# Layer-0 attention: spreading the sync queue's quad reloads and DRAM zeroing over the duo loop

A Trainium2 kernel in raw Bass, reviewed for correctness before it was run.

## The reference

~~~python
import numpy as np
import jax
import jax.numpy as jnp
def _softmax(x, axis=-1):
    return jax.nn.softmax(x, axis=axis)
def _gelu(x):
    return jax.nn.gelu(x, approximate=True)
def _silu(x):
    return jax.nn.silu(x)
def _sigmoid(x):
    return jax.nn.sigmoid(x)
def _layernorm(x, axis=-1, eps=1e-05):
    m = jnp.mean(x, axis=axis, keepdims=True)
    v = jnp.var(x, axis=axis, keepdims=True)
    return (x - m) / jnp.sqrt(v + eps)
def _scatter_add(tgt, idx, src, axis=0):
    return tgt.at[idx].add(src)
def _segment_sum(src, seg, n):
    return jax.ops.segment_sum(src, seg, n)
kernel_name = 'mk_recurrent_d2_jaxref_r8_fc92ab'
def setup_inputs(seed: int=0):
    np.random.seed(seed)
    _w = jnp.asarray
    def _L0_attn_setup():
        import jax, jax.numpy as jnp
        import numpy as np
        B, N, D, H = (2, 256, 128, 16)
        HD = D // H
        SCALING = (D / H) ** 0.5
        EPS = 1e-05
        key = jax.random.key(seed)
        k1, k2, k3 = jax.random.split(key, 3)
        return {'z': jax.random.normal(k1, (B, N, D), dtype=jnp.float32), 'ln_scale': jnp.ones((D,), dtype=jnp.float32), 'ln_bias': jnp.zeros((D,), dtype=jnp.float32), 'w_qkv': jax.random.normal(k2, (D, 3 * D), dtype=jnp.float32) * D ** (-0.5), 'w_proj': jax.random.normal(k3, (D, D), dtype=jnp.float32) * D ** (-0.5), 'b_proj': jnp.zeros((D,), dtype=jnp.float32)}
    _L0_attn_in = _L0_attn_setup()
    def _L0_ffn_setup():
        import jax, jax.numpy as jnp
        import numpy as np
        DIM = 128
        def _reference_tuple_inner(x, W_r, W_k, W_v, mu_r, mu_k):
            B, T, C = x.shape
            x_prev = jnp.concatenate([jnp.zeros((B, 1, C), x.dtype), x[:, :-1, :]], axis=1)
            xr = mu_r * x + (1.0 - mu_r) * x_prev
            xk = mu_k * x + (1.0 - mu_k) * x_prev
            r = jax.nn.sigmoid(jnp.einsum('btc,dc->btd', xr, W_r))
            k = jnp.einsum('btc,dc->btd', xk, W_k)
            k_act = jnp.square(jax.nn.relu(k))
            out = r * jnp.einsum('btc,dc->btd', k_act, W_v)
            new_state = x[:, -1, :]
            return (out, new_state)
        key = jax.random.key(seed)
        ks = jax.random.split(key, 6)
        B, T, C = (8, 256, DIM)
        x = jax.random.normal(ks[0], (B, T, C), dtype=jnp.float32)
        s = 1.0 / np.sqrt(C)
        W_r = jax.random.uniform(ks[1], (C, C), jnp.float32, -s, s)
        W_k = jax.random.uniform(ks[2], (C, C), jnp.float32, -s, s)
        W_v = jax.random.uniform(ks[3], (C, C), jnp.float32, -s, s)
        mu_r = jax.random.uniform(ks[4], (C,), jnp.float32)
        mu_k = jax.random.uniform(ks[5], (C,), jnp.float32)
        return {'x': x, 'W_r': W_r, 'W_k': W_k, 'W_v': W_v, 'mu_r': mu_r, 'mu_k': mu_k}
    _L0_ffn_in = _L0_ffn_setup()
    def _L1_attn_setup():
        import jax, jax.numpy as jnp
        import numpy as np
        N_HEAD = 16
        N_LANDMARKS = 64
        N_ITER = 6
        def _landmarks(t, nL):
            B, nh, T, hs = t.shape
            return t.reshape(B, nh, nL, T // nL, hs).mean(axis=3)
        def _iterative_inv(K, n_iter=N_ITER):
            I = jnp.eye(K.shape[-1], dtype=K.dtype)
            denom = jnp.max(jnp.sum(K, axis=-2), axis=-1)[..., None, None]
            V = K.swapaxes(-1, -2) / denom
            for _ in range(n_iter):
                KV = K @ V
                V = 0.25 * V @ (13.0 * I - KV @ (15.0 * I - KV @ (7.0 * I - KV)))
            return V
        key = jax.random.key(seed)
        k1, k2, k3 = jax.random.split(key, 3)
        B, T, C = (4, 512, 128)
        x = jax.random.normal(k1, (B, T, C), dtype=jnp.float32)
        W_attn = jax.random.normal(k2, (C, 3 * C), dtype=jnp.float32) * (1.0 / np.sqrt(C))
        W_proj = jax.random.normal(k3, (C, C), dtype=jnp.float32) * (1.0 / np.sqrt(C))
        return {'x': x, 'W_attn': W_attn, 'W_proj': W_proj}
    _L1_attn_in = _L1_attn_setup()
    def _L1_ffn_setup():
        import jax, jax.numpy as jnp
        import numpy as np
        E = 8
        K = 2
        CAP_RATIO = 1.05
        key = jax.random.key(seed)
        ks = jax.random.split(key, 4)
        B, S, D, H = (2, 256, 128, 512)
        x = jax.random.normal(ks[0], (B, S, D), jnp.float32)
        Wg = jax.random.normal(ks[1], (E, D), jnp.float32) * 0.02
        W1 = jax.random.normal(ks[2], (E, D, H), jnp.float32) * 0.02
        b1 = jnp.zeros((E, H), jnp.float32)
        W2 = jax.random.normal(ks[3], (E, H, D), jnp.float32) * 0.02
        b2 = jnp.zeros((E, D), jnp.float32)
        return {'x': x, 'Wg': Wg, 'W1': W1, 'b1': b1, 'W2': W2, 'b2': b2}
    _L1_ffn_in = _L1_ffn_setup()
    _d = {'L0_attn_z': _L0_attn_in['z'], 'L0_attn_ln_scale': _L0_attn_in['ln_scale'], 'L0_attn_ln_bias': _L0_attn_in['ln_bias'], 'L0_attn_w_qkv': _L0_attn_in['w_qkv'], 'L0_attn_w_proj': _L0_attn_in['w_proj'], 'L0_attn_b_proj': _L0_attn_in['b_proj'], 'L0_ffn_W_r': _L0_ffn_in['W_r'], 'L0_ffn_W_k': _L0_ffn_in['W_k'], 'L0_ffn_W_v': _L0_ffn_in['W_v'], 'L0_ffn_mu_r': _L0_ffn_in['mu_r'], 'L0_ffn_mu_k': _L0_ffn_in['mu_k'], 'L1_attn_W_attn': _L1_attn_in['W_attn'], 'L1_attn_W_proj': _L1_attn_in['W_proj'], 'L1_ffn_Wg': _L1_ffn_in['Wg'], 'L1_ffn_W1': _L1_ffn_in['W1'], 'L1_ffn_b1': _L1_ffn_in['b1'], 'L1_ffn_W2': _L1_ffn_in['W2'], 'L1_ffn_b2': _L1_ffn_in['b2']}
    _x0 = _d['L0_attn_z']
    _d['L0_attn_z'] = jax.random.normal(jax.random.fold_in(jax.random.key(seed), 1), (4, 1024, 128), dtype=_x0.dtype)
    del _x0
    return _d
def reference(L0_attn_z, L0_attn_ln_scale, L0_attn_ln_bias, L0_attn_w_qkv, L0_attn_w_proj, L0_attn_b_proj, L0_ffn_W_r, L0_ffn_W_k, L0_ffn_W_v, L0_ffn_mu_r, L0_ffn_mu_k, L1_attn_W_attn, L1_attn_W_proj, L1_ffn_Wg, L1_ffn_W1, L1_ffn_b1, L1_ffn_W2, L1_ffn_b2):
    def _L0_attn_ref(z, ln_scale, ln_bias, w_qkv, w_proj, b_proj):
        import jax, jax.numpy as jnp
        import numpy as np
        B, N, D, H = (2, 256, 128, 16)
        HD = D // H
        SCALING = (D / H) ** 0.5
        EPS = 1e-05
        b, n, d = z.shape
        mu = jnp.mean(z, axis=-1, keepdims=True)
        var = jnp.mean(jnp.square(z - mu), axis=-1, keepdims=True)
        zn = (z - mu) / jnp.sqrt(var + EPS) * ln_scale + ln_bias
        qkv = zn @ w_qkv
        qkv5 = qkv.reshape(b, n, H, HD, 3)
        q = jnp.transpose(qkv5[..., 0], (0, 2, 1, 3))
        k = jnp.transpose(qkv5[..., 1], (0, 2, 1, 3))
        v = jnp.transpose(qkv5[..., 2], (0, 2, 1, 3))
        scores = jnp.einsum('bhqd,bhkd->bhqk', q, k) / SCALING
        att = jax.nn.softmax(scores, axis=-1)
        out = jnp.einsum('bhal,bhlv->bhav', att, v)
        out = jnp.transpose(out, (0, 2, 1, 3)).reshape(b, n, d)
        out = out @ w_proj + b_proj
        return z + out
    def _L0_ffn_ref(x, W_r, W_k, W_v, mu_r, mu_k):
        import jax, jax.numpy as jnp
        import numpy as np
        DIM = 128
        def _reference_tuple_inner(x, W_r, W_k, W_v, mu_r, mu_k):
            B, T, C = x.shape
            x_prev = jnp.concatenate([jnp.zeros((B, 1, C), x.dtype), x[:, :-1, :]], axis=1)
            xr = mu_r * x + (1.0 - mu_r) * x_prev
            xk = mu_k * x + (1.0 - mu_k) * x_prev
            r = jax.nn.sigmoid(jnp.einsum('btc,dc->btd', xr, W_r))
            k = jnp.einsum('btc,dc->btd', xk, W_k)
            k_act = jnp.square(jax.nn.relu(k))
            out = r * jnp.einsum('btc,dc->btd', k_act, W_v)
            new_state = x[:, -1, :]
            return (out, new_state)
        return _reference_tuple_inner(x, W_r, W_k, W_v, mu_r, mu_k)[0]
    def _L1_attn_ref(x, W_attn, W_proj):
        import jax, jax.numpy as jnp
        import numpy as np
        N_HEAD = 16
        N_LANDMARKS = 64
        N_ITER = 6
        def _landmarks(t, nL):
            B, nh, T, hs = t.shape
            return t.reshape(B, nh, nL, T // nL, hs).mean(axis=3)
        def _iterative_inv(K, n_iter=N_ITER):
            I = jnp.eye(K.shape[-1], dtype=K.dtype)
            denom = jnp.max(jnp.sum(K, axis=-2), axis=-1)[..., None, None]
            V = K.swapaxes(-1, -2) / denom
            for _ in range(n_iter):
                KV = K @ V
                V = 0.25 * V @ (13.0 * I - KV @ (15.0 * I - KV @ (7.0 * I - KV)))
            return V
        B, T, C = x.shape
        nh, nL = (N_HEAD, N_LANDMARKS)
        hs = C // nh
        qkv = x @ W_attn
        q, k, v = jnp.split(qkv, 3, axis=-1)
        def heads(t):
            return t.reshape(B, T, nh, hs).transpose(0, 2, 1, 3)
        q, k, v = (heads(q), heads(k), heads(v))
        q_l = _landmarks(q, nL)
        k_l = _landmarks(k, nL)
        L = jax.nn.softmax(jnp.einsum('bhtd,bhld->bhtl', q, k_l), axis=-1)
        P = _iterative_inv(jax.nn.softmax(jnp.einsum('bhld,bhmd->bhlm', q_l, k_l), axis=-1))
        N = jax.nn.softmax(jnp.einsum('bhld,bhtd->bhlt', q_l, k), axis=-1)
        y = L @ (P @ (N @ v))
        y = y.transpose(0, 2, 1, 3).reshape(B, T, C)
        return y @ W_proj
    def _L1_ffn_ref(x, Wg, W1, b1, W2, b2):
        import jax, jax.numpy as jnp
        import numpy as np
        E = 8
        K = 2
        CAP_RATIO = 1.05
        B, S, D = x.shape
        T = B * S
        xf = x.reshape(T, D)
        gates = jax.nn.softmax(xf @ Wg.T, axis=-1)
        topw, topi = jax.lax.top_k(gates, K)
        C = int(round(K * T * CAP_RATIO / E))
        e_ord = topi.T.reshape(-1)
        tok_ord = jnp.tile(jnp.arange(T), K)
        oh = jax.nn.one_hot(e_ord, E, dtype=jnp.int32)
        cnt = jnp.take_along_axis(jnp.cumsum(oh, 0) - oh, e_ord[:, None], 1)[:, 0]
        within = cnt < C
        pos = jnp.where(within, cnt, C)
        x_disp = xf[tok_ord]
        buf = jnp.zeros((E, C + 1, D), xf.dtype).at[e_ord, pos].add(x_disp)[:, :C]
        h = jax.nn.gelu(jnp.einsum('ecd,edh->ech', buf, W1) + b1[:, None, :], approximate=False)
        y = jnp.einsum('ech,ehd->ecd', h, W2) + b2[:, None, :]
        y_ord = y[e_ord, jnp.minimum(pos, C - 1)] * within[:, None].astype(y.dtype)
        y_tk = y_ord.reshape(K, T, D).transpose(1, 0, 2)
        cw = topw * within.reshape(K, T).T.astype(topw.dtype)
        out = jnp.einsum('tk,tkd->td', cw, y_tk)
        return out.reshape(B, S, D)
    x = L0_attn_z
    xn = _layernorm(x, axis=-1)
    s = _L0_attn_ref(xn, L0_attn_ln_scale, L0_attn_ln_bias, L0_attn_w_qkv, L0_attn_w_proj, L0_attn_b_proj)
    g = _silu(_L0_ffn_ref(xn, L0_ffn_W_r, L0_ffn_W_k, L0_ffn_W_v, L0_ffn_mu_r, L0_ffn_mu_k))
    x = x + s * g
    xn = _layernorm(x, axis=-1)
    s = _L1_attn_ref(xn, L1_attn_W_attn, L1_attn_W_proj)
    g = _silu(_L1_ffn_ref(xn, L1_ffn_Wg, L1_ffn_W1, L1_ffn_b1, L1_ffn_W2, L1_ffn_b2))
    x = x + s * g
    return x
_drawn_inputs = setup_inputs
def setup_inputs(seed=0):
    import zlib
    import numpy as np
    out = dict(_drawn_inputs(seed))
    spreads = {'L0_attn_ln_scale': (1.0, 0.6),
     'L0_attn_ln_bias': (0.0, 0.8),
     'L0_attn_b_proj': (0.0, 0.8),
     'L1_ffn_b1': (0.0, 0.8),
     'L1_ffn_b2': (0.0, 0.8)}
    factors = {'L0_attn_w_qkv': 8.0,
     'L0_attn_w_proj': 8.0,
     'L0_ffn_W_r': 6.143,
     'L0_ffn_mu_r': 8.0,
     'L1_attn_W_attn': 8.0,
     'L1_attn_W_proj': 8.0,
     'L1_ffn_Wg': 8.0,
     'L1_ffn_W1': 8.0,
     'L1_ffn_W2': 8.0}
    for name, (base, spread) in spreads.items():
        noise = np.random.default_rng([zlib.crc32(name.encode()), seed]).standard_normal(out[name].shape)
        drawn = base * np.exp(spread * noise) if base else spread * noise
        out[name] = jnp.asarray(drawn.astype(out[name].dtype))
    for name, factor in factors.items():
        out[name] = (out[name] * factor).astype(out[name].dtype)
    return out
~~~

## The kernel before

This version passed the check below.

Parts that the change does not touch are left out, as marked.

~~~python
import concourse.bass as bass
from concourse import mybir
from contextlib import ExitStack
F32 = mybir.dt.float32
BF16 = mybir.dt.bfloat16
I32 = mybir.dt.int32
ALU = mybir.AluOpType
ACT = mybir.ActivationFunctionType
AX = mybir.AxisListType
P = 128
B, T, D, H, HD = 4, 1024, 128, 16, 8
NT = B * T // P
TB = T // P
EPS = 1e-5
ATT_SCALE = float(HD) ** -0.5
NPART = 3
ROWS = NPART * NPART * HD
KROWS = 96
XROWS = ROWS + NPART
HQ = 4
QUADS = B * H // HQ
LM = 64
PAIRS = H // 2
NPAIR = B * PAIRS
E, TOPK = 8, 2
CAP = int(round(TOPK * B * T * 1.05 / E))
ENTRIES = TOPK * B * T
XT = -(-CAP // P)
LASTROWS = CAP - (XT - 1) * P
HID = 512
HC = HID // P
ROW = D + 2
BANK = 512
# ... lines 34 to 48 left out
def make(nc, ctx, ins):
# ... lines 50 to 53 left out
    g.sb = lambda name, shape, dt=F32: ctx.enter_context(nc.sbuf_tensor(name, shape, dt))
    sems = {}
    def sem(name):
        if name not in sems:
            sems[name] = nc.alloc_semaphore(name=name)
# ... lines 59 to 64 left out
    def release():
        while cleared:
            nc.release_semaphore(cleared.pop())
    g.sem, g.clear, g.release = sem, clear, release
    g.dram = lambda name, shape, dt=F32: nc.dram_tensor(name, shape, dt, kind="Internal").ap()
    g.ps = ctx.enter_context(nc.psum_tensor("psum", [P, 8 * BANK], F32))
    g.bank = lambda k, n=1: g.ps[:, k * BANK:(k + n) * BANK]
    g.X = g.sb("x_res", [P, NT, D])
    g.XNW = g.sb("x_norm", [P, NT, ROW])
    g.XN = g.XNW[:, :, 0:D]
    g.G = g.sb("gate_or_attn", [P, NT, D])
    g.ident = g.sb("ident", [P, P])
    g.wqkv0 = g.sb("wqkv0", [P, 3, P])
    g.wproj0 = g.sb("wproj0", [P, P])
    g.wr2 = [g.sb(f"wr{i}", [P, P]) for i in range(2)]
    g.wk2 = [g.sb(f"wk{i}", [P, P]) for i in range(2)]
    g.wvT = g.sb("wvT", [P, P])
    g.wqkv1 = g.sb("wqkv1", [P, 3 * P])
    g.wproj1 = g.sb("wproj1", [P, P])
    g.wgT = g.sb("wgT", [P, E])
    g.b1T = g.sb("b1T", [P, E * HC])
    g.cols = g.sb("cols", [P, 8])
    g.bproj = g.sb("bproj", [P, P])
    g.eps_pow = g.sb("eps_pow", [P, TB])
    g.mask4 = g.sb("mask4", [P, 4])
    g.headmask = g.sb("headmask", [P, H])
    g.q_ops = g.dram("q_ops", [QUADS, HQ, NPART, HD, T], BF16)
    g.k_ops = g.dram("k_ops", [QUADS, HQ, 2 * NPART - 1, HD, T], BF16)
    g.v_ops = g.dram("v_ops", [QUADS, P, HQ, TB * 2 * HD])
    g.av_out = g.dram("av_out", [QUADS, HQ, 2 * HD, T])
    g.x_disp = g.dram("x_disp", [E * CAP + ENTRIES, ROW])
    g.y_tok = g.dram("y_tok", [ENTRIES + 2 * XT * P, D])
    g.recs = g.dram("recs", [B, H, T])
    g.q1_keep = g.dram("q1_keep", [B, P, T])
    return g
def rows_times(nc, dst, lhs, rhs):
    n = rhs.shape[1]
    for t in range(TB):
        last = nc.tensor.matmul(dst[:, t * n:(t + 1) * n], lhs[:, t * P:(t + 1) * P], rhs, start=True, stop=True)
    return last
def wide(nc, dst, lhs, rhs):
    for j in range(T // BANK):
        last = nc.tensor.matmul(dst[:, j * BANK:(j + 1) * BANK], lhs, rhs[:, j * BANK:(j + 1) * BANK],
                                start=True, stop=True)
    return last
def fold(link, nc, tmp, dst, src, op):
    n = src.shape[1]
    link(nc.gpsimd.tensor_tensor(tmp[:, 0:n, 0:4], src[:, :, 0:4], src[:, :, 4:8], op))
    link(nc.gpsimd.tensor_tensor(tmp[:, 0:n, 4:6], tmp[:, 0:n, 0:2], tmp[:, 0:n, 2:4], op))
    link(nc.gpsimd.tensor_tensor(dst.unsqueeze(2), tmp[:, 0:n, 4:5], tmp[:, 0:n, 5:6], op))
ITERS = 6
COUNTS = 2
AHEAD = 12
GR = 8
NG = NPAIR // GR
SLOTS = 3
DUOS = 2 * QUADS
MROWS = 64
MAXES = 2 * TB
ITEMS = MAXES + 1
LATE = 2
T_GROUP = 5
LEAD = ITEMS + LATE - 2 * T_GROUP
EARLY = 1
RECS = B - 1
PROJECT_AT = (0, 1, 2, 3)
E_RING = 12
DISP_ROW = CAP * ROW // 5
DISP_PIECES = -(-DISP_ROW // 2048)
PIECES = DISP_PIECES + ENTRIES * D // P // 2048
LOADS0 = 16 * (4 * NPART + 1)
STORED = (48, 48, 32)
def project(g, dst, oT, which=range(TB)):
    for t in which:
        last = g.nc.tensor.matmul(dst[:, t * P:(t + 1) * P], oT[:, t * P:(t + 1) * P], g.wproj0[:, :],
                                  start=True, stop=True)
    return last
def layer0_inputs(g):
    nc, sem = g.nc, g.sem
    g.tiles0 = ExitStack()
    keep = lambda name, shape, dt=F32: g.tiles0.enter_context(nc.sbuf_tensor(name, shape, dt))
    g.q0 = [keep(f"b_q{c}", [KROWS, HQ, T], BF16) for c in range(SLOTS)]
    g.k0 = [keep(f"b_k{c}", [KROWS, HQ, T], BF16) for c in range(SLOTS)]
    g.qo = [keep(f"b_qo{c}", [P, HQ // 2, T], BF16) for c in range(SLOTS)]
    g.ko = [keep(f"b_ko{c}", [P, HQ // 2, T], BF16) for c in range(SLOTS)]
    g.v0 = [keep(f"b_v{c}", [P, HQ * P + 2 * HD]) for c in range(SLOTS)]
    part = [[keep(f"a_{c}{i}", [P, T], BF16) for i in range(NPART)] for c in "qk"]
    vs = keep("a_vs", [P, H, TB, 2 * HD])
    g.mx = keep("b_mx", [P, 2, 2, TB, 2])
    with ExitStack() as mem:
        sb = lambda name, shape, dt=F32: mem.enter_context(nc.sbuf_tensor(name, shape, dt))
        st = sb("a_stats", [P, B, TB, 6])
        mv = sb("a_mean_var", [P, B, TB, 2])
        v8 = sb("a_v8", [P, B, TB])
        rstd = sb("a_rstd", [P, B, TB])
        t8 = sb("a_t8", [P, B, TB])
        r28 = sb("a_r28", [P, B, TB])
        znb = sb("a_znb", [P, TB, D])
        xnT = sb("a_xnT", [P, T + 1])
        znT = sb("a_znT", [P, T])
        res = [sb(f"a_res{c}", [P, T]) for c in "qk"]
        rg = sb("a_rg", [P, T])
        ka = sb("a_ka", [P, T])
        kaT = sb("a_kaT", [P, T])
        pr = sb("a_pr", [P, T])
        sg = sb("a_sg", [P, T])
    raw, wrkv = pr[:, 0:3 * D], sg[:, 0:3 * D].rearrange("p (i d) -> p i d", i=3)
    wg, b1raw = sg[0:E, 3 * D:4 * D], sg[0:E * HC, 4 * D:5 * D]
    D0, D1, D2, D3 = (g.bank(2 * i, 2) for i in range(4))
    tiles = lambda ap: ap.rearrange("p (n c) -> p n c", c=P)
    with nc.Block() as block:
        @block.vector
        def _(dve):
            def stats(b):
                dve.wait_ge(sem(f"a_x{b}"), 16)
                for t in range(TB):
                    nc.vector.bn_stats(st[:, b, t, :], g.X[:, b * TB + t, :]).then_inc(sem("a_stats"), 1)
                dve.wait_ge(sem("a_stats"), (b + 1) * TB)
                for t in range(TB):
                    nc.vector.bn_aggr(mv[:, b, t, :], st[:, b, t, :]).then_inc(sem("a_moments"), 1)
                dve.wait_ge(sem("a_moments"), (b + 1) * TB)
                nc.vector.tensor_scalar(v8[:, b, :], mv[:, b, :, 1], EPS, None, ALU.add).then_inc(sem("a_var"), 1)
            def xn(b):
                dve.wait_ge(sem("a_rstd"), b + 1)
                for t in range(TB):
                    nc.vector.tensor_scalar(g.XN[:, b * TB + t, :], g.X[:, b * TB + t, :], mv[:, b, t, 0:1],
                                            rstd[:, b, t:t + 1], ALU.subtract, ALU.mult).then_inc(sem("a_xn"), 1)
            def zn(b):
                dve.wait_ge(sem("a_xn"), (b + 1) * TB)
                dve.wait_ge(sem("a_r28"), b + 1)
                if b >= 1:
                    dve.wait_ge(sem("a_zT_ps"), b)
                for t in range(TB):
# ... lines 198 to 236 left out
            for b in range(B):
# ... lines 238 to 260 left out
                nc.vector.tensor_tensor(g.G[:, b * TB:(b + 1) * TB, :], tiles(pr[:, :]), tiles(sg[:, :]), ALU.mult)\
                  .then_inc(sem("a_gate"), 1)
            for c in range(SLOTS):
                nc.vector.memset(g.v0[c][:, HQ * P:], 0.0).then_inc(sem("b_rows_set"), 1)
        @block.gpsimd
        def _(pool):
# ... lines 267 to 280 left out
            for b in range(B):
# ... lines 282 to 288 left out
                if b == 1:
                    pool.wait_ge(sem("a_r28"), 2)
                    for c in range(SLOTS):
                        nc.gpsimd.memset(g.k0[c][64:KROWS, :, :].rearrange("p h t -> p (h t)").bitcast(F32),
                                         1.0 + 0x3F80 / 2 ** 23).then_inc(sem("b_ones"), 1)
# ... lines 294 to 386 left out
                    dst = D1[:, t * P:(t + 1) * P]
                    nc.tensor.matmul(dst, now[:, t * P:(t + 1) * P], g.wr2[0][:, :], start=True, stop=False)
                    last = nc.tensor.matmul(dst, before[:, t * P:(t + 1) * P], g.wr2[1][:, :], start=False, stop=True)
                last.then_inc(sem("a_r"), 1)
                if b + 1 < B:
                    transposed_x(b + 1)
                else:
                    pe.wait_ge(sem("b_loaded0"), LOADS0)
                    pe.wait_ge(sem("a_vs"), B)
                    first_maxima(0, 1)
                pe.wait_ge(sem("a_kact"), b + 1)
                pe.wait_ge(sem("a_res"), 2 * b + 2)
                rows_times(nc, D3, kaT, g.wvT[:, :]).then_inc(sem("a_kv"), 1)
                if b + 1 < B:
                    transposed_z(b + 1)
                else:
                    pe.wait_ge(sem("a_sigr"), B)
                    first_maxima(1, FIRST)
        @block.sync
        def _(sp):
            xin = g.x_in.rearrange("b (n p) d -> p (b n) d", p=P)
            def load_x(b):
                sp.dma_start(g.X[:, b * TB:(b + 1) * TB, :], xin[:, b * TB:(b + 1) * TB, :]).then_inc(sem(f"a_x{b}"), 16)
            load_x(0)
            for i, w in enumerate((g.W_r, g.W_k, g.W_v)):
                sp.dma_start(wrkv[:, i, :], w[:, :]).then_inc(sem("w_loaded"), 16)
            sp.dma_start(wg, g.Wg[:, :]).then_inc(sem("w_loaded"), 16)
            sp.dma_start(b1raw, g.b1.rearrange("e (c p) -> (e c) p", p=P)).then_inc(sem("w_loaded"), 16)
            for i, v in enumerate((g.ln_scale, g.ln_bias, g.mu_r, g.mu_k)):
                sp.dma_start(g.cols[:, i:i + 1], v.rearrange("(p a) -> p a", a=1))\
                  .then_inc(sem("w_loaded"), 16)
            sp.dma_start(raw, g.w_qkv[:, :]).then_inc(sem("w_loaded"), 16)
            for b in range(1, B):
                load_x(b)
            sp.dma_start(g.wproj0[:, :], g.w_proj[:, :]).then_inc(sem("setup_moved"), 16)
            sp.dma_start(g.wqkv1[:, :], g.W_attn[:, :]).then_inc(sem("setup_moved"), 16)
            sp.dma_start(g.wproj1[:, :], g.W_proj[:, :]).then_inc(sem("setup_moved"), 16)
            sp.dma_start(g.bproj[:, :], g.b_proj.rearrange("(a n) -> a n", a=1).broadcast_to([P, D]))\
              .then_inc(sem("setup_moved"), 16)
            for b in range(B):
                quads = slice(b * (H // HQ), (b + 1) * (H // HQ))
                for i in range(NPART):
                    sp.wait_ge(sem(f"a_part{i + 1}"), 2 * b + 2)
                    for j, ops, slots in ((0, g.q_ops, (i,)), (1, g.k_ops, (i, i + NPART) if i + 1 < NPART else (i,))):
                        for slot in slots:
                            sp.dma_start(ops[quads, :, slot, :, :].rearrange("q h d t -> (q h) d t"), part[j][i][:, :])\
                              .then_inc(sem(f"a_stored{i}"), 16)
                    if i == 0:
                        sp.wait_ge(sem("a_vs"), b + 1)
                        sp.wait_ge(sem("a_const"), 2)
                        sp.dma_start(g.v_ops[quads, :, :, :].rearrange("q p h n -> p q h n"),
                                     vs[:, :, :, :].rearrange("p (q h) n c -> p q h (n c)", q=H // HQ))\
                          .then_inc(sem("a_v_stored"), 16)
                if b == 1:
                    wait_for_parts(g, sp, 0)
                    sp.wait_ge(sem("b_ones"), SLOTS)
                    load_quad(g, sp, 0, 0)
            sp.wait_ge(sem("setup_moved"), 16 * 4)
def wait_for_parts(g, sp, b):
    for i in range(NPART):
        sp.wait_ge(g.sem(f"a_stored{i}"), STORED[i] * (b + 1))
    sp.wait_ge(g.sem("a_v_stored"), 16 * (b + 1))
def load_quad(g, sp, quad, c):
    def moved(dst, src):
        sp.dma_start(dst, src).then_inc(g.sem(f"b_loaded{c}"), 16)
    for m in range(NPART):
        lo = NPART * HD * ((m + 2) % NPART)
        n = min(NPART * HD, MROWS - lo) // HD
        flat = "h i d t -> (i d) h t"
        moved(g.q0[c][lo:lo + NPART * HD, :, :], g.q_ops[quad, :, :, :, :].rearrange(flat))
        moved(g.k0[c][lo:lo + NPART * HD, :, :], g.k_ops[quad, :, m:m + NPART, :, :].rearrange(flat))
        odd = slice(MROWS + lo, MROWS + lo + n * HD)
        moved(g.qo[c][odd, :, :], g.q_ops[quad, 1:HQ:2, 0:n, :, :].rearrange(flat))
        moved(g.ko[c][odd, :, :], g.k_ops[quad, 1:HQ:2, m:m + n, :, :].rearrange(flat))
    moved(g.v0[c][:, 0:HQ * P], g.v_ops[quad, :, :, :].rearrange("p h n -> p (h n)"))
FIRST = 5
def maxima_scores(g, q, k, qo, ko, n, p, i):
    t, keys = slice(i // 2 * P, i // 2 * P + P), slice(i % 2 * BANK, i % 2 * BANK + BANK)
    g.nc.tensor.matmul(g.bank(2 * (n % 2)), q[0:MROWS, 2 * p, t], k[0:MROWS, 2 * p, keys], start=True, stop=True)
    return g.nc.tensor.matmul(g.bank(2 * (n % 2) + 1), qo[MROWS:P, p, t], ko[MROWS:P, p, keys], start=True, stop=True)
def max_items():
    seq = []
    for d in range(DUOS):
        for i in range(MAXES):
            if i == LATE and d:
                seq.append((d - 1, None))
            seq.append((d, i))
    return seq + [(DUOS - 1, None)]
def layer0_attention(g):
    nc, sem = g.nc, g.sem
    with ExitStack() as mem:
        sb = lambda name, shape, dt=F32: mem.enter_context(nc.sbuf_tensor(name, shape, dt))
        ex = sb("b_exp_ring", [P, E_RING, BANK])
        acc = sb("b_acc", [P, 2, BANK])
        m = sb("b_m", [P, 2, MAXES])
        neg_rest = sb("b_neg_rest", [MAXES, P])
        neg = sb("b_neg", [MAXES, NPART, P], BF16)
        zeros = sb("b_zeros", [P, 2048])
        dens = sb("d_dens", [P, RECS, P])
        num = sb("d_num", [P, T])
        den = sb("d_den", [P, T])
        oT = sb("d_oT", [P, EARLY, T])
        sm = sb("d_small", [P, 5, TB])
    t1, xc = (ap[:, :].rearrange("p (n d) -> p n d", d=D) for ap in (num, den))
    g.tiles0.close()
    q, k, v, qo, ko, mx = g.q0, g.k0, g.v0, g.qo, g.ko, g.mx
    s8, mu8, ss8, v8, rstd8 = (sm[:, i, :] for i in range(5))
    S = g.bank(0, 2)
    tiles = lambda ap: ap.rearrange("p (n c) -> p n c", c=P)
    AV = g.bank(4)
    seq = max_items()
    through = lambda kb: 2 * (kb + 1) + (kb >= T_GROUP)
    upto = lambda d, kb: min(len(seq), ITEMS * (d + 1) - 1 + LEAD + through(kb))
    with nc.Block() as block:
        @block.vector
        def _(dve):
            def item(n):
                d, i = seq[n]
                dve.wait_ge(sem("b_max_scores"), n + 1)
                if i is not None:
                    pair = g.bank(2 * (n % 2), 2).rearrange("p (h x) -> p h x", h=2)
                    nc.vector.reduce_max(mx[:, d % 2, :, i // 2, i % 2], pair, AX.X).then_inc(sem("b_max_done"), 1)
                    if i == MAXES - 1:
                        dve.wait_ge(sem("b_max_done"), n + 1)
                        nc.vector.reduce_max(m[:, d % 2, :], mx[:, d % 2, :, :, :].rearrange("p h t a -> p (h t) a"),
                                             AX.X).then_inc(sem("b_m"), 1)
                    return
                mT = g.bank(2 * (n % 2))[0:MAXES, 0:P]
                if d:
                    dve.wait_ge(sem("b_m_loaded"), 16 * NPART * d)
                nc.vector.tensor_scalar(neg[:, 0, :], mT, -1.0, None, ALU.mult).then_inc(sem("b_first"), 1)
                dve.wait_ge(sem("b_first"), d + 1)
                nc.vector.scalar_tensor_tensor(neg_rest[:, :], mT, -1.0, neg[:, 0, :], ALU.mult, ALU.subtract)\
                  .then_inc(sem("b_max_done"), 1)
            for n in range(FIRST, upto(0, -1)):
                item(n)
            for d in range(DUOS):
                for n in range(upto(d, -1), upto(d, TB - 1)):
                    item(n)
                b = d // 8 - 1
                if 0 <= b < RECS and d % 8 == 3:
                    dve.wait_ge(sem("d_dens"), 16 * (b + 1))
                    nc.vector.reciprocal(dens[:, b, :], dens[:, b, :]).then_inc(sem("d_recs"), 1)
                if 0 <= b < EARLY and d % 8 == 7:
                    dve.wait_ge(sem("d_loaded"), 32 * (b + 1))
                    nc.vector.tensor_tensor(oT[:, b, :], num[:, :], den[:, :], ALU.mult).then_inc(sem("d_oT"), 1)
# ... lines 533 to 550 left out
        def _(act):
            def evacuate(d):
                act.wait_ge(sem("b_av"), TB * (d + 1))
                if d >= 2:
                    act.wait_ge(sem(f"b_stored{d % 2}"), 16 * 4 * (d // 2))
                act.activation(acc[:, d % 2, :], AV, ACT.Copy).then_inc(sem("b_acc"), 1)
            for d in range(DUOS):
                for u in range(4 * TB):
                    n = 4 * TB * d + u
                    act.wait_ge(sem("b_scores"), n + 1)
                    if n >= E_RING:
                        act.wait_ge(sem("b_av"), (n - E_RING) // 4 + 1)
                    act.activation(ex[:, n % E_RING, :], g.bank(5 + n % 3), ACT.Exp, scale=ATT_SCALE)\
                       .then_inc(sem("b_exp_done"), 1)
                    if u == 3 and d:
                        evacuate(d - 1)
            evacuate(DUOS - 1)
        @block.tensor
        def _(pe):
            def item(n):
                d, i = seq[n]
                s, p = d // 2 % SLOTS, d % 2
                if i == 0 and p == 0 and d:
                    pe.wait_ge(sem(f"b_loaded{s}"), LOADS0 * (d // 2 // SLOTS + 1))
                if n >= 2:
                    pe.wait_ge(sem("b_max_done"), n - 1)
# ... lines 577 to 582 left out
            def times_v(group):
                d, kb = group // TB, group % TB
                s, p = d // 2 % SLOTS, d % 2
                pe.wait_ge(sem("b_exp_done"), 4 * (group + 1))
                if kb == 0 and d:
                    pe.wait_ge(sem("b_acc"), d)
                for i in range(4):
                    at_v = (2 * p + i // 2) * P + kb * 2 * HD
                    last = nc.tensor.matmul(AV[32 * i:32 * i + 32, :], v[s][:, at_v:at_v + 32],
                                            ex[:, (4 * group + i) % E_RING, :], start=(kb == 0), stop=(kb == TB - 1))
                last.then_inc(sem("b_av"), 1)
            def project_piece(piece):
                if piece == 0:
# ... lines 596 to 598 left out
                project(g, S, oT[:, 0, :], range(piece * n, (piece + 1) * n)).then_inc(sem("d_s"), 1)
            pe.wait_ge(sem("b_rows_set"), SLOTS)
            for n in range(FIRST, upto(0, -1)):
                item(n)
            for d in range(DUOS):
                s, p = d // 2 % SLOTS, d % 2
                pe.wait_ge(sem("b_m_loaded"), 16 * NPART * (d + 1))
                for kb in range(TB):
                    if d == DUOS - 1 and kb in PROJECT_AT:
                        project_piece(PROJECT_AT.index(kb))
                    for i in range(4):
                        n, h, half = 4 * (TB * d + kb) + i, 2 * p + i // 2, i % 2
                        if n >= 3:
                            pe.wait_ge(sem("b_exp_done"), n - 2)
                        nc.tensor.matmul(g.bank(5 + n % 3), k[s][0:XROWS, h, kb * P:(kb + 1) * P],
                                         q[s][0:XROWS, h, half * BANK:(half + 1) * BANK],
                                         start=True, stop=True).then_inc(sem("b_scores"), 1)
                        if i == 2 and d + kb:
                            times_v(TB * d + kb - 1)
                    for n in range(upto(d, kb - 1), upto(d, kb)):
# ... lines 619 to 621 left out
        def _(pool):
            nc.gpsimd.memset(zeros[:, :], 0.0).then_inc(sem("b_zeros"), 1)
            def parts(d):
                pool.wait_ge(sem("b_max_done"), seq.index((d, None)) + 1)
                nc.gpsimd.tensor_copy(neg[:, 1, :], neg_rest[:, :]).then_inc(sem("b_second"), 1)
                pool.wait_ge(sem("b_second"), d + 1)
# ... lines 628 to 637 left out
                  .then_inc(sem("d_recs_kept"), 16)
            def load_values(b):
                pool.wait_ge(sem("d_recs_kept"), 16 * (b + 1))
                if b < EARLY:
                    if b:
                        pool.wait_ge(sem("d_oT"), b)
                    src = g.av_out[b * 4:b * 4 + 4, :, 0:HD, :].rearrange("q h d t -> (q h) d t")
                    pool.dma_start(num[:, :], src).then_inc(sem("d_loaded"), 16)
                    src = g.recs[b:b + 1, :, :].rearrange("a h t -> (a h) t").unsqueeze(1).broadcast_to([H, HD, T])
                    pool.dma_start(den[:, :], src).then_inc(sem("d_loaded"), 16)
            def biased(b):
                xn = g.XN[:, b * TB:(b + 1) * TB, :]
                nc.gpsimd.tensor_tensor(xn, xn, g.bproj[:, :].unsqueeze(1).broadcast_to([P, TB, D]), ALU.add)\
                      .then_inc(sem("d_biased"), 1)
            for d in range(DUOS):
                parts(d)
                if 1 <= d <= B:
                    biased(d - 1)
                b = d // 8 - 1
                if 0 <= b < RECS and d % 8 == 3:
                    load_sums(b)
                if 0 <= b < RECS and d % 8 == 5:
                    store_reciprocals(b)
                if 0 <= b < RECS and d % 8 == 6:
                    load_values(b)
            for b in range(EARLY):
                pool.wait_ge(sem("d_var"), b + 1)
                nc.gpsimd.tensor_tensor(rstd8, v8, g.eps_pow[:, :], ALU.pow).then_inc(sem("d_rstd"), 1)
        @block.sync
        def _(sp):
            def store_maxima(d):
                for i in range(NPART):
                    if i == 0:
                        sp.wait_ge(sem("b_max_done"), seq.index((d, None)) + 1)
                    else:
                        sp.wait_ge(sem(("b_second", "b_third")[i - 1]), d + 1)
                    dst = q[d // 2 % SLOTS][ROWS + i:ROWS + i + 1, 2 * (d % 2):2 * (d % 2) + 2, :]
                    sp.dma_start(dst.rearrange("r h (t x) -> r (h t) x", x=P), neg[:, i, :])\
                      .then_inc(sem("b_m_loaded"), 16)
            def store_values(d):
                sp.wait_ge(sem("b_acc"), d + 1)
                for i in range(4):
                    dst = g.av_out[d // 2, 2 * (d % 2) + i // 2, :, i % 2 * BANK:(i % 2 + 1) * BANK]
                    sp.dma_start(dst, acc[32 * i:32 * i + 2 * HD, d % 2, :]).then_inc(sem(f"b_stored{d % 2}"), 16)
            disp = g.x_disp[0:E * CAP, :].rearrange("(q r) d -> q (r d)", q=E * 5)
            kept = g.y_tok[0:ENTRIES, :].rearrange("(q r) d -> q (r d)", q=P)
            def zero(piece):
                i = 2048 * piece
                if piece < DISP_PIECES:
                    n = min(2048, DISP_ROW - i)
                    sp.dma_start(disp[:, i:i + n], zeros[0:E * 5, 0:n]).then_inc(sem("disp_zeroed"), 16)
                else:
                    i -= 2048 * DISP_PIECES
                    sp.dma_start(kept[:, i:i + 2048], zeros[:, :]).then_inc(sem("disp_zeroed"), 16)
            for c in range(1, SLOTS):
                load_quad(g, sp, c, c)
            store_maxima(0)
            sp.wait_ge(sem("b_zeros"), 1)
            for d in range(DUOS):
                if d + 1 < DUOS:
                    store_maxima(d + 1)
                store_values(d)
                if d < PIECES:
                    zero(d)
                if d % 2 and d // 2 + SLOTS < QUADS:
                    sp.wait_ge(sem("b_av"), TB * (d + 1))
                    wait_for_parts(g, sp, (d // 2 + SLOTS) // 4)
                    load_quad(g, sp, d // 2 + SLOTS, d // 2 % SLOTS)
            for s in range(2):
                sp.wait_ge(sem(f"b_stored{s}"), 16 * 4 * QUADS)
            sp.wait_ge(sem("disp_zeroed"), 16 * PIECES)
def heads_of(ap, mask, n):
    return ap.unsqueeze(1).broadcast_to([P, H, n]), over_last(mask, n)
COUPLES = ((0, 2), (1, 3), (4, 6), (5, 7))
NC = len(COUPLES)
VL = D + E
def layer0_outputs(g):
    nc, sem = g.nc, g.sem
    g.LG = g.sb("logits", [P, NT, E])
    g.KS = g.sb("k_softmax", [P, NPAIR, LM])
    g.NV = g.sb("nv", [P, NPAIR, HD])
    g.KL = g.sb("kl_sums", [P, B, LM])
    g.CW = g.sb("choice_weight", [P, TOPK, NT])
    g.gates = g.sb("r_gates", [P, NT, E])
    g.gx = g.sb("r_gx", [P, NT, E])
    g.oh = g.sb("r_onehot", [P, TOPK, NT, E])
    g.rsum = g.sb("r_sum", [P, NT])
    g.fold = g.sb("r_fold", [P, TOPK * NT, 6])
    g.idx = g.sb("r_idx", [P, TOPK, NT])
    g.upper = g.sb("r_upper", [P, P])
    g.ones = g.sb("r_ones", [P, P])
    g.iint = g.sb("r_iota_int", [P, E + TOPK * NT], I32)
    g.iof = g.sb("r_iota", [P, E + TOPK * NT])
    with ExitStack() as mem:
        sb = lambda name, shape, dt=F32: mem.enter_context(nc.sbuf_tensor(name, shape, dt))
        dens = sb("c_dens", [P, P])
        num = sb("c_num", [P, T])
        den = sb("c_den", [P, T])
        oT = sb("c_oT", [P, T])
        sm = sb("c_small", [P, 8, TB])
        t1 = sb("c_t1", [P, TB, D])
        xc = sb("c_xc", [P, TB, D])
        xT = sb("c_xT", [P, T])
        xsum = sb("c_xsum", [P, LM])
        qT = sb("c_qT", [P, T])
        kT = sb("c_kT", [P, T])
        vl = sb("c_vl", [P, TB, VL])
        wvl = sb("c_wvl", [P, VL])
        kl = sb("c_kl", [P, LM])
        qlm = sb("c_qlm", [P, HQ, LM])
        kx = sb("c_kx", [P, HQ, 2, LM])
        ke = sb("c_ke", [P, PAIRS, LM])
        en = sb("c_en", [P, 2, T])
        enT = sb("c_enT", [P, TB, H * LM])
        nvT = sb("c_nvT", [P, 4, LM])
        nm = sb("c_nm", [P, PAIRS])
        nden = sb("c_nden", [P, PAIRS])
        nrec = sb("c_nrec", [P, PAIRS])
    D0, D3, D1, D2 = (g.bank(2 * i, 2) for i in range(4))
    s8, mu8, ss8, v8, rstd8, kmx, ksum, krec = (sm[:, i, :] for i in range(8))
    tiles = lambda ap: ap.rearrange("p (n c) -> p n c", c=P)
    QSUM, KSUM = D0[:, 0:LM], D0[:, LM:2 * LM]
    KPS = g.bank(4, 4).rearrange("p (j x) -> p j x", j=4)[:, :, 0:2 * LM].rearrange("p j (r n) -> p j r n", r=2)
    NVPS = D0[:, 0:4 * LM].rearrange("p (i n) -> p i n", i=4)
    NVT = lambda r: D0[:, BANK + r * P:BANK + (r + 1) * P]
    vl_at = lambda t: slice((1 + t // 3) * BANK + t % 3 * VL, (1 + t // 3) * BANK + (t % 3 + 1) * VL)
    strip = lambda p: slice(32 * (p // 2), 32 * (p // 2) + 32)
    landmarks = lambda p: qlm[strip(p), 2 * (p % 2):2 * (p % 2) + 2, :].rearrange("p h n -> p (h n)")
    place = lambda p: next(2 * c + pair.index(p) for c, pair in enumerate(COUPLES) if p in pair)
    mine = lambda n: slice(n * TB, (n + 1) * TB)
    with nc.Block() as block:
        @block.vector
        def _(dve):
# ... lines 771 to 828 left out
            def batch(b):
# ... lines 830 to 840 left out
                for c in range(NC):
# ... lines 842 to 847 left out
                    else:
                        for part in ((0,), (1, 2), (3, 4), (5,))[c]:
                            router(part)
                    if b == 0 and c == 0:
                        dve.wait_ge(sem("c_dens"), 16)
                        nc.vector.reciprocal(dens[:, :], dens[:, :]).then_inc(sem("c_recs"), 1)
# ... lines 854 to 909 left out
        def _(act):
            def batch(b):
# ... lines 912 to 932 left out
                for c in range(NC):
# ... lines 934 to 942 left out
                    transposed_out(c, 0)
                    if c == 0 and b == B - 1:
                        act.wait_ge(sem("r_gx"), 1)
                        act.activation(g.gates[:, :, :], g.gx[:, :, :], ACT.Exp).then_inc(sem("r_exp"), 1)
# ... lines 947 to 955 left out
        def _(pe):
# ... lines 957 to 964 left out
            def batch(b):
# ... lines 966 to 996 left out
                def transposed(c, s):
# ... lines 998 to 1003 left out
                    if c == 0:
                        pe.wait_ge(sem("c_v"), 2 * (b + 1))
                        if s and b + 1 < B:
                            pe.wait_ge(sem("c_t1"), b + 2 - EARLY)
                    for t in range(TB):
# ... lines 1009 to 1073 left out
STEPS = 4
TURNS = NT // STEPS
SPAN = STEPS * P
# ... lines 1077 to 1086 left out
def inverse_and_routing(g):
# ... lines 1088 to 1095 left out
    ZW = LM + HD
    with ExitStack() as mem:
        sb = lambda name, shape, dt=F32: mem.enter_context(nc.sbuf_tensor(name, shape, dt))
        AZ = sb("i_az", [P, NPAIR, ZW])
        X = sb("i_x", [P, NPAIR, LM])
# ... lines 1101 to 1106 left out
    PR = 3 * NG
# ... lines 1108 to 1286 left out
def layer1_attention(g):
# ... lines 1288 to 1292 left out
    with ExitStack() as mem:
        sb = lambda name, shape, dt=F32: mem.enter_context(nc.sbuf_tensor(name, shape, dt))
# ... lines 1295 to 1301 left out
    SC = g.bank(0, 4).rearrange("p (i c) -> p i c", c=BANK)[:, :, 0:HQ * LM].rearrange("p i (h n) -> p i h n", n=LM)
    qs, klm, sums, spread = g.qs, g.klm, g.sums, g.spread
    LT = g.bank(4, 2)
    NUM, DEN, WIDE, OUT = ([g.bank(k)] * (TURNS - 1) + [g.bank(e)] for k, e in ((6, 1), (7, 0), (7, 2), (7, 3)))
    NUM_AT, DEN_AT, SPREAD_AT, OUT_AT = 2, 3, 4, 5
    with nc.Block() as block:
# ... lines 1308 to 1328 left out
        def _(dve):
# ... lines 1330 to 1337 left out
            for n in range(NT):
# ... lines 1339 to 1343 left out
                for half in range(2):
                    i = slice(2 * half, 2 * half + 2)
                    nc.vector.tensor_tensor(lx[:, n % 2, i, :, :], SC[:, i, :, :],
                                            mh[:, n % 2, i, :].unsqueeze(3).broadcast_to([P, 2, HQ, LM]), ALU.subtract)\
                      .then_inc(sem("f_lx"), 1)
                if n >= STEPS + DEN_AT and n % STEPS == DEN_AT % STEPS:
                    reciprocals(n // STEPS - 1)
                if n >= STEPS + SPREAD_AT and n % STEPS == SPREAD_AT % STEPS:
                    divided(n // STEPS - 2)
            reciprocals(TURNS - 1)
# ... lines 1354 to 1356 left out
        def _(act):
            def transposed_out(n):
                k, s = n // STEPS, n % STEPS
                act.wait_ge(sem("f_lT_ps"), n + 1)
                if k >= 2 and s == 0:
                    act.wait_ge(sem("f_den"), k - 1)
                act.activation(lT[:, k % 2, :, s * P:(s + 1) * P], LT.rearrange("p (n c) -> p n c", c=P), ACT.Copy)\
# ... lines 1364 to 1373 left out
            for n in range(NT):
                if n >= STEPS + SPREAD_AT and n % STEPS == SPREAD_AT % STEPS:
                    spread_out(n // STEPS - 2)
                act.wait_ge(sem("f_lx"), 2 * (n + 1))
# ... lines 1378 to 1381 left out
                if n >= 1:
                    transposed_out(n - 1)
                if n >= STEPS + OUT_AT and n % STEPS == OUT_AT % STEPS:
                    kept(n // STEPS - 2)
            transposed_out(NT - 1)
# ... lines 1387 to 1390 left out
        def _(pe):
            def scores(n):
                k, s, b = n // STEPS, n % STEPS, n // TB
                pe.wait_ge(sem(f"f_q{k % 2}"), 16 * (k // 2 + 1))
                for i in range(4):
                    if n >= 1 and i % 2 == 0:
                        pe.wait_ge(sem("f_lx"), 2 * n - 1 + i // 2)
                    rows = slice(32 * i, 32 * i + 32)
# ... lines 1399 to 1417 left out
            def denominators(k, which=range(STEPS)):
                if 1 <= k < TURNS - 1:
                    pe.wait_ge(sem("f_out"), k)
                for s in which:
                    pe.wait_ge(sem("f_lT"), STEPS * k + s + 1)
                    for r in range(2):
                        for j in range(4):
                            last = nc.tensor.matmul(DEN[k][32 * j:32 * j + 32, 0:P], sums[:, s, r, :],
                                                    lT[:, k % 2, 2 * j + r, s * P:(s + 1) * P],
                                                    start=(s == 0 and r == 0), stop=(s == STEPS - 1 and r == 1))
                    if s == STEPS - 1:
                        last.then_inc(sem("f_den"), 1)
# ... lines 1430 to 1444 left out
            for n in range(NT):
                scores(n)
                for stage, turn in stages:
                    k, s = (n - turn) // STEPS - 1, (n - turn) % STEPS
                    if s == 0 and k >= 0:
                        stage(k)
                if n >= 1:
# ... lines 1452 to 1461 left out
CHUNKS = [(i * CAP // 3, (i + 1) * CAP // 3) for i in range(3)]
GROUPS = ((0, 4), (4, 8), (8, XT))
LAST_GROUPS = ((0, 3), (3, 6), (6, XT))
LAST_CHUNKS = [(lo * P, min(hi * P, CAP)) for lo, hi in LAST_GROUPS]
def experts(g):
    nc, sem = g.nc, g.sem
    with ExitStack() as mem:
        sb = lambda name, shape, dt=F32: mem.enter_context(nc.sbuf_tensor(name, shape, dt))
# ... lines 1470 to 1479 left out
    SENT = 16 * XT
    NCH = len(CHUNKS)
    XLOADS, WLOADS = 16 * 2, 16 * 3
    LAST = E // 2 - 1
    ex = lambda j, per, c, n: j * (2 * per) + (c * per + n)
    rows = lambda t: P if t < XT - 1 else LASTROWS
    final = lambda j, c: j == LAST and c == 1
    def hidden_part(j, c, n):
        if final(j, c):
# ... lines 1489 to 1642 left out
PARTS = 2 * B
def combine(g):
    nc, sem = g.nc, g.sem
    with ExitStack() as mem:
        sb = lambda name, shape, dt=F32: mem.enter_context(nc.sbuf_tensor(name, shape, dt))
# ... lines 1648 to 1699 left out
_INS = ['L0_attn_z', 'L0_attn_ln_scale', 'L0_attn_ln_bias', 'L0_attn_w_qkv', 'L0_attn_w_proj', 'L0_attn_b_proj',
        'L0_ffn_W_r', 'L0_ffn_W_k', 'L0_ffn_W_v', 'L0_ffn_mu_r', 'L0_ffn_mu_k', 'L1_attn_W_attn', 'L1_attn_W_proj',
        'L1_ffn_Wg', 'L1_ffn_W1', 'L1_ffn_b1', 'L1_ffn_W2', 'L1_ffn_b2']
_OUTS = [((B, T, D), 'float32')]
def kernel(**inputs):
# ... lines 1705 to 1710 left out
    for name in _INS:
        a = _np.ascontiguousarray(inputs[name])
        arrays[f"in_{name}_dram"] = a
        args.append(nc.dram_tensor(f"in_{name}_dram", a.shape, _mybir.dt.from_np(a.dtype), kind="ExternalInput").ap())
    for i, (shape, dtype) in enumerate(_OUTS):
        dt = _mybir.dt.from_np(_np.dtype(dtype))
        args.append(nc.dram_tensor(f"out_{i}_dram", shape, dt, kind="ExternalOutput").ap())
# ... lines 1718 to 1722 left out
~~~

## The change

The sync engine used to issue all thirteen reload transfers of a quad at one odd duo, and one zeroing transfer after each of the first eighteen duos. The change splits each reload into two halves issued on consecutive duos through a new `parts` argument of `load_quad`. It also places the zeroing pieces by a table, `ZERO_AT`, so that they fall on the duos with the lighter half or after the last reload. The aim is a more even DMA load, so that the small, urgent transfers of maxima and attention values queue behind less bulk traffic.

~~~diff
--- before.py
+++ after.py
@@ -131,8 +131,10 @@
 E_RING = 12
 DISP_ROW = CAP * ROW // 5
 DISP_PIECES = -(-DISP_ROW // 2048)
 PIECES = DISP_PIECES + ENTRIES * D // P // 2048
+SOONER, LATER = range(2), range(2, NPART + 1)
+ZERO_AT = [2 * i for i in range(DISP_PIECES)] + [2 * (QUADS - SLOTS) + 1 + i for i in range(PIECES - DISP_PIECES)]
 LOADS0 = 16 * (4 * NPART + 1)
 STORED = (48, 48, 32)
 def project(g, dst, oT, which=range(TB)):
     for t in which:
@@ -445,21 +447,23 @@
 def wait_for_parts(g, sp, b):
     for i in range(NPART):
         sp.wait_ge(g.sem(f"a_stored{i}"), STORED[i] * (b + 1))
     sp.wait_ge(g.sem("a_v_stored"), 16 * (b + 1))
-def load_quad(g, sp, quad, c):
+def load_quad(g, sp, quad, c, parts=range(NPART + 1)):
     def moved(dst, src):
         sp.dma_start(dst, src).then_inc(g.sem(f"b_loaded{c}"), 16)
-    for m in range(NPART):
+    for m in parts:
+        if m == NPART:
+            moved(g.v0[c][:, 0:HQ * P], g.v_ops[quad, :, :, :].rearrange("p h n -> p (h n)"))
+            continue
         lo = NPART * HD * ((m + 2) % NPART)
         n = min(NPART * HD, MROWS - lo) // HD
         flat = "h i d t -> (i d) h t"
         moved(g.q0[c][lo:lo + NPART * HD, :, :], g.q_ops[quad, :, :, :, :].rearrange(flat))
         moved(g.k0[c][lo:lo + NPART * HD, :, :], g.k_ops[quad, :, m:m + NPART, :, :].rearrange(flat))
         odd = slice(MROWS + lo, MROWS + lo + n * HD)
         moved(g.qo[c][odd, :, :], g.q_ops[quad, 1:HQ:2, 0:n, :, :].rearrange(flat))
         moved(g.ko[c][odd, :, :], g.k_ops[quad, 1:HQ:2, m:m + n, :, :].rearrange(flat))
-    moved(g.v0[c][:, 0:HQ * P], g.v_ops[quad, :, :, :].rearrange("p h n -> p (h n)"))
 FIRST = 5
 def maxima_scores(g, q, k, qo, ko, n, p, i):
     t, keys = slice(i // 2 * P, i // 2 * P + P), slice(i % 2 * BANK, i % 2 * BANK + BANK)
     g.nc.tensor.matmul(g.bank(2 * (n % 2)), q[0:MROWS, 2 * p, t], k[0:MROWS, 2 * p, keys], start=True, stop=True)
@@ -696,14 +700,16 @@
             for d in range(DUOS):
                 if d + 1 < DUOS:
                     store_maxima(d + 1)
                 store_values(d)
-                if d < PIECES:
-                    zero(d)
-                if d % 2 and d // 2 + SLOTS < QUADS:
-                    sp.wait_ge(sem("b_av"), TB * (d + 1))
-                    wait_for_parts(g, sp, (d // 2 + SLOTS) // 4)
-                    load_quad(g, sp, d // 2 + SLOTS, d // 2 % SLOTS)
+                if d in ZERO_AT:
+                    zero(ZERO_AT.index(d))
+                new = (d - 1) // 2 + SLOTS
+                if d and new < QUADS:
+                    if d % 2:
+                        sp.wait_ge(sem("b_av"), TB * (d + 1))
+                        wait_for_parts(g, sp, new // 4)
+                    load_quad(g, sp, new, new % SLOTS, (LATER, SOONER)[d % 2])
             for s in range(2):
                 sp.wait_ge(sem(f"b_stored{s}"), 16 * 4 * QUADS)
             sp.wait_ge(sem("disp_zeroed"), 16 * PIECES)
 def heads_of(ap, mask, n):
~~~

## The check

The check is the build for the chip, then a run in the instruction-level simulator with its race detector on. The run must end, and the outputs must be finite and agree with the reference within bounds. The ways it can end:

A. it passes
B. a data race: two accesses to the same memory (SBUF, PSUM or DRAM) that nothing orders, a PSUM bank conflict among them
C. a semaphore race: a wait that different increments can meet, or an increment or clear that is not ordered with a wait and can change what the wait sees
D. deadlock or hang: instructions wait on each other for ever, whether the build finds the cycle, the simulator stops, or the run times out
E. NaN or inf turns up in an output or on the way
F. wrong values: finite, but they differ from the reference by more than the check allows
G. a read of memory that was never written or still holds another tile's data, or an access out of bounds
H. the build refuses the kernel: no space, an operand or instruction that the hardware rules do not allow, or a check of the builder such as low-precision accumulation
I. the chip stops the program with an error

## The review, before the run

**Zero schedule.** `CAP` is 1075, so `DISP_ROW` = 1075·130/5 = 27950 and `DISP_PIECES` = 14. `PIECES` = 14 + 4 = 18. `ZERO_AT` is 0, 2, …, 26 followed by 2·13+1+i = 27, 28, 29, 30. That is eighteen distinct values, all below `DUOS` = 32. `ZERO_AT.index(d)` therefore runs through pieces 0 to 17 once each. The last `disp` piece keeps n = 27950 − 26624 = 1326. The closing `sp.wait_ge(sem("disp_zeroed"), 16 * PIECES)` wants 288 and gets 288. It also keeps the `zeros` tile alive until the transfers land.

**Which halves go out.** For odd d, `new = (d - 1) // 2 + SLOTS` equals the old `d // 2 + SLOTS`. The following even d gives the same `new`.
- d=1 sends parts 0 and 1 of quad 3, and d=2 sends parts 2 and 3.
- The last pair is d=25 and d=26, for quad 15. At d=27 and later `new` is 16 or more, and d=0 is excluded by `if d and`.
- `new % SLOTS` equals the former `d // 2 % SLOTS`, since the two differ by exactly `SLOTS`.

**Semaphore counts.** `SOONER` issues 2·4 = 8 transfers. `LATER` issues 4 + 1 = 5, with the v transfer at `m == NPART`. The sum is 13, so 208 per quad matches `LOADS0`. Calls with the default `range(NPART + 1)` issue the same thirteen in the old order. A partial load cannot meet PE's wait of `LOADS0 * (d // 2 // SLOTS + 1)`, which needs both halves.

**Reuse of a slot.** The even half has no wait of its own, but SP has already passed `sp.wait_ge(sem("b_av"), TB * (d + 1))` on the odd trip. That covers the last `times_v` of the slot's old quad. PE order puts every score and maxima matmul of that quad before it. `wait_for_parts` was passed for the same `new`, so the DRAM operands are complete too. The next load into the slot comes after PE has consumed this one, so increments of two loads cannot mix in `b_loaded{c}`.

**Rows.** Parts 0, 1 and 2 write rows 48–71, 0–23 and 24–47 of `q0` and `k0`. `store_maxima` writes rows 72–74 of `q`, disjoint from them. The v transfer writes columns 0–511 and leaves the zeroed tail alone.

**Deadlock, the place that deserves the least trust.** The second half now leaves one duo later, so the lookahead of the maxima must not need it first.
- Item 0 of duo D sits at n = 17D − 1, and `upto(d, kb)` = 17d + 25 + `through(kb)`. With D = d + 2 this needs `through(kb)` > 8, so PE waits on `b_loaded` for duo D during duo D − 2 at kb = 4.
- Quad `new` begins at D = 2·new. Its second half leaves on SP trip 2·new − 4 = D − 4.
- On that trip `store_maxima(D - 3)` needs item (D − 3, None), at n = 17(D − 2) + 1, which PE issues in duo D − 4 at kb = 5.
- `store_values(D - 4)` needs `b_acc` ≥ D − 3, hence `b_av` = 8(D − 3). PE reaches that in duo D − 3 at kb = 0, and ACT evacuates at u == 3 there.
- All of this precedes duo D − 2, kb = 4, by more than a duo. For quad 3 it is duo 3, kb = 0 against duo 4, kb = 4. No cycle.

SP has no new wait, so Pool's and ACT's dependence on `b_stored`, and PE's and DVE's on `b_m_loaded`, is not tightened.

**Build and numerics.** The new globals use names already defined above them, and no tile, shape or dtype changes. Each transfer has the same access pattern as before. A clash of `SOONER` or `LATER` with an unseen module name is possible but unlikely. The arithmetic is unchanged.

Chances: A 95%, B 1%, C 1%, D 1%, E 0.3%, F 0.7%, G 0.4%, H 0.5%, I 0.1%.

Forecast: A

## The result

The version passed the check. It also gave the right result on a Trainium2 chip.

## An earlier try

An earlier version of this change deadlocked:

~~~text
DeadlockException: Deadlock detected!
simulate(): machine quiescent with 5 timeline(s) still parked — deadlock:
  core 0 I-11139: parked on SemWait { wait: SyncWait { sync_type: semaphore, id: 175, ant_name: Some("disp_zeroed"), wait_mode: sem_ge_imm, wait_value: Some(288), wait_reg: None }, receive_overhead_ns: 0 }
  core 0 I-11141: parked on SemWait { wait: SyncWait { sync_type: semaphore, id: 97, ant_name: Some("barrier_Pool_Activation_PE_DVE_SP_release"), wait_mode: sem_ge_imm, wait_value: Some(1), wait_reg: None }, receive_overhead_ns: 4 }
  core 0 I-11143: parked on SemWait { wait: SyncWait { sync_type: semaphore, id: 97, ant_name: Some("barrier_Pool_Activation_PE_DVE_SP_release"), wait_mode: sem_ge_imm, wait_value: Some(1), wait_reg: None }, receive_overhead_ns: 12 }
  core 0 I-11145: parked on SemWait { wait: SyncWait { sync_type: semaphore, id: 97, ant_name: Some("barrier_Pool_Activation_PE_DVE_SP_release"), wait_mode: sem_ge_imm, wait_value: Some(1), wait_reg: None }, receive_overhead_ns: 11 }
[cut]
~~~

From that version to this one:

~~~diff
--- before.py
+++ after.py
@@ -127,19 +127,19 @@
 LEAD = ITEMS + LATE - 2 * T_GROUP
 EARLY = 1
 RECS = B - 1
 PROJECT_AT = (0, 1, 2, 3)
 E_RING = 12
 DISP_ROW = CAP * ROW // 5
 DISP_PIECES = -(-DISP_ROW // 2048)
 PIECES = DISP_PIECES + ENTRIES * D // P // 2048
 SOONER, LATER = range(2), range(2, NPART + 1)
-ZERO_AT = [2 * i for i in range(DISP_PIECES)] + [2 * (QUADS - SLOTS) + i for i in range(PIECES - DISP_PIECES)]
+ZERO_AT = [2 * i for i in range(DISP_PIECES)] + [2 * (QUADS - SLOTS) + 1 + i for i in range(PIECES - DISP_PIECES)]
 LOADS0 = 16 * (4 * NPART + 1)
 STORED = (48, 48, 32)
 def project(g, dst, oT, which=range(TB)):
     for t in which:
         last = g.nc.tensor.matmul(dst[:, t * P:(t + 1) * P], oT[:, t * P:(t + 1) * P], g.wproj0[:, :],
                                   start=True, stop=True)
     return last
 def layer0_inputs(g):
     nc, sem = g.nc, g.sem
~~~

## Which parts matter

Each of these was run through the same check:

- the change without its part at lines 700 to 705 (from `if d < PIECES:`) of the kernel before: passed the check

## Why

**The zero table.** `zero(ZERO_AT.index(d))` runs once for each trip whose number is in the table, so the table must hold `PIECES` different values below `DUOS`. With `CAP` = 1075, `DISP_PIECES` is 14 and `PIECES` is 18. The first part of the table is 0, 2, …, 26. `QUADS - SLOTS` is 13, so the second part starts at 2·13 + 1 = 27 and runs to 30. That makes eighteen distinct trips below 32. Pieces 0 to 17 go out once each, and 18·16 = 288 meets `sp.wait_ge(sem("disp_zeroed"), 16 * PIECES)`.

**What the earlier try shows.** There the second part began at `2 * (QUADS - SLOTS) + i`, which is 26, and 26 was already the last value of the first part. `if d in ZERO_AT:` is true once at d = 26, and `index` returns the first match, 13. Index 14 is never returned, so piece 14, the first slice of `y_tok`, was never issued. Seventeen transfers give 272.

In code order, SP's zeroing calls stand in the `d` loop and the wait for 288 stands after it, as the last line of SP's block. No instruction is left that could add the missing 16. The tool text agrees: one timeline is parked on `disp_zeroed` with `wait_value: Some(288)`. The three others printed are parked on a release barrier, which SP had not passed. The list is cut, so the fifth is not seen.

**Which half is loaded when.** The earlier try carried the same split loads, and its SP had come past the whole `d` loop to the last wait. No wait inside that loop was starved. `SOONER` gives 8 transfers and `LATER` 5, together 13·16 = 208 = `LOADS0`. A `LATER` that dropped `m == NPART` would leave 192, and PE's wait on `b_loaded` would starve (not run). Without `if d and`, trip 0 would compute `new` = -1 + 3 = 2 and send five extra transfers into slot 2, so PE's count for quad 2 could be met early (not run).

**Slot reuse.** The even half has no wait of its own. It follows `sp.wait_ge(sem("b_av"), TB * (d + 1))` and `wait_for_parts(g, sp, new // 4)` of the trip before, on the same engine and for the same `new`. Both halves need their full sum before PE reads. The Trainium skill, "DMA: Bandwidth & Descriptors", says that an intermediate count does not tell which bytes have landed. Each wait of PE on `b_loaded` in the code shown is for a multiple of 208.

**Margin for the later half.** The later half for the quad that begins at duo D leaves on trip D − 4. PE first needs it at item 17D − 1, reached in duo D − 2 at kb = 4. By the same count trip D − 3 would also do (not run). On trip D − 2, `store_maxima(D - 1)` stands before the load and needs item 17D + 1, which PE places after item 17D − 1. SP and PE would then wait for each other (not run).

**The part left out.** With the old loop body and the new `load_quad`, the check passed. So the `parts` argument alone did no harm in the check, and the new schedule is not needed for correctness. No run shown tells whether it saves time.

## On a chip

A simulator pass alone leaves open how transfers overlap in real time. Here the version also gave the right result on a Trainium2 chip, which is one result and not a proof for every completion order. The orderings rest on the code: the wait on `b_av` before a slot is reloaded, and full-sum waits on `b_loaded` and `disp_zeroed`.

## The review in hindsight

The forecast was right. The step that decided it is the first one: "That is eighteen distinct values, all below `DUOS` = 32", with 288 wanted and 288 given. The earlier try failed on that point, with 26 in the table twice, so writing the table out as numbers separates the two versions.

The split of the loads was also counted correctly: 8 + 5 = 13 transfers, and the later half issued more than a duo before PE needs it.

One weakness is real but small. The review gave the least trust to the lookahead of the maxima, where there is a margin of one more trip. The zero table had no margin at all: a single repeated value loses a transfer without any error at the call. The review checked the table and concluded that each piece goes out once, but did not spell out what a repeat would do: `d in` fires once and `index` returns the first match.

## What to carry to other kernels

When a counter schedule becomes a table used with `in` and `index`, write the table out and check that its values are distinct, in range and as many as the final wait expects. A repeated value drops one transfer without a message, and the total wait then starves. When one group of transfers is split over two trips, add the halves up against the consumer's wait and find the last trip on which the second half can still leave.
